# A change to a kernel

A Trainium2 kernel in raw Bass. Each change is traced through the code before it is run; then its result is given, and at the end why.

## The kernel

This version passes the check below. Parts that the changes do not touch are left out, as marked.

~~~python
from contextlib import ExitStack
import concourse.bass as bass
from concourse import mybir
ALU = mybir.AluOpType
ACT = mybir.ActivationFunctionType
AX = mybir.AxisListType
F32 = mybir.dt.float32
F16 = mybir.dt.float16
P = 128
LN_EPS = 1e-5
TOPK_EPS = 1e-20
ACT_SCALE = 64.0
W_SCALE = 64.0
HID_SCALE = 4.0
def flamingo_gated_layer(nc, x, ctx_kv, g_xattn, g_ffn, W, b, gamma, beta,
                         gate_w, w_gate, w_up, w_down, ws_gate, ws_up, ws_down, out):
    B, S, H = x.shape
    V = ctx_kv.shape[1]
    E, _, D = w_gate.shape
    assert S == P and H == P and D == 2 * P
    T = 4
    G = B // T
    TH = T * H
    TV = T * V
    NE = E + 1
    C = D // P
    UNITS = C * NE
    NBUF = 3
    UBUF = 3
    LAG = 2
    assert NE % NBUF == 0 and UNITS % UBUF == 0
    with ExitStack() as stack:
        def sb(name, shape, dt=F32):
            return stack.enter_context(nc.sbuf_tensor(name, shape, dt))
        def ps(name, shape):
            return stack.enter_context(nc.psum_tensor(name, shape, F32))
        def sem(name):
            return stack.enter_context(nc.semaphore(name))
        ident = sb("ident", [P, P])
        w_rows = sb("w_rows", [P, 2 * H])
        w_ctx_T = sb("w_ctx_T", [P, H])
        w_qry_T = sb("w_qry_T", [P, H])
        gain = sb("gain", [P, TH])
        shift = sb("shift", [P, TH])
        g_raw = sb("g_raw", [P, 2])
        g_tanh = sb("g_tanh", [P, 2])
        ffn_gain = sb("ffn_gain", [P, 1])
        first_code = sb("first_code", [P, T, E])
        w_f32 = sb("w_f32", [P, NE, 3, D])
        w_hi = sb("w_hi", [P, NE, 3, D], F16)
        w_lo = sb("w_lo", [P, NE, 3, D], F16)
        gw_f32 = sb("gw_f32", [P, E])
# ... lines 53 to 61 stand in the diff
        mean_x = sb("mean_x", [P, B])
        half_diff = sb("half_diff", [P, B])
        sq_sum = sb("sq_sum", [P, B])
        var_x = sb("var_x", [P, B])
        rstd_x = sb("rstd_x", [P, B])
# ... lines 67 to 81 stand in the diff
        x1 = sb("x1", [P, TH])
        hn = sb("hn", [P, TH])
        logit = sb("logit", [P, T, E])
        top = sb("top", [P, T])
        code = sb("code", [P, T, E])
        best = sb("best", [P, T])
        one1 = sb("one1", [P, T, E])
        logit2 = sb("logit2", [P, T, E])
# ... lines 90 to 95 stand in the diff
        sum_two = sb("sum_two", [P, T])
        weight = sb("weight", [P, T, E])
        silu = sb("silu", [P, UBUF, TH])
        hid = sb("hid", [P, UBUF, TH])
        hid_hi = sb("hid_hi", [P, NBUF, C, TH], F16)
        hid_lo = sb("hid_lo", [P, NBUF, C, TH], F16)
        gate_ps = [ps(f"gate_ps{c}", [P, TH]) for c in range(C)]
        up_ps = [ps(f"up_ps{c}", [P, TH]) for c in range(C)]
# ... lines 104 to 121 stand in the diff
        rstd_ready = sem("rstd_ready")
        xn_ready = sem("xn_ready")
        xT_in_ps = sem("xT_in_ps")
        ctxT_in_ps = sem("ctxT_in_ps")
# ... lines 126 to 135 stand in the diff
        proj_in_ps = sem("proj_in_ps")
        pn_ready = sem("pn_ready")
        x1_ready = sem("x1_ready")
        hn_ready = sem("hn_ready")
        hT_in_ps = sem("hT_in_ps")
        hT_hi_ready = sem("hT_hi_ready")
        hT_lo_ready = sem("hT_lo_ready")
        logit_in_ps = sem("logit_in_ps")
        logit_read = sem("logit_read")
        below_ready = sem("below_ready")
        expo_ready = sem("expo_ready")
        gate_in_ps = sem("gate_in_ps")
        up_in_ps = sem("up_in_ps")
        silu_ready = sem("silu_ready")
        hid_ready = sem("hid_ready")
        hid_hi_ready = sem("hid_hi_ready")
        hid_lo_ready = sem("hid_lo_ready")
        y_in_ps = sem("y_in_ps")
        y_added = sem("y_added")
        stored = sem("stored")
# ... lines 156 to 207 stand in the diff
            def rstd_pow(a, n):
                power(rstd[:, :], var_eps[:, :], T, norm_count(a, n))
            def shifted(a):
                pool.tensor_tensor(xs[:, :], x_all[:, bass.ts(a, TH)], shift[:, :], ALU.add).then_inc(pool_step, 1)
            def residual(a):
# ... lines 213 to 234 stand in the diff
            def body(g, last=False):
# ... lines 236 to 250 stand in the diff
            with pool.Fori(0, G - 1) as g:
                body(g)
# ... lines 253 to 297 stand in the diff
                act.wait_ge(gate_in_ps, u + 1)
                if not isinstance(u, int) or u >= UBUF:
                    act.wait_ge(hid_ready, u - UBUF + 1)
                act.activation(silu[:, b, :], gate_ps[c][:, :], ACT.Silu,
                               scale=1.0 / (ACT_SCALE * W_SCALE)).then_inc(silu_ready, 1)
            def hid_high(g, k, c):
                s = NE * g + k
                u = C * s + c
# ... lines 306 to 321 stand in the diff
            hid_high(0, 0, 0)
            silu_unit(0, 1, 0)
            hid_high(0, 0, 1)
            silu_unit(0, 1, 1)
            hid_high(0, 1, 0)
            def body(g, last=False):
                for k in range(LAG, NE if last else NE + LAG):
                    silu_unit(g, k, 0)
# ... lines 330 to 346 stand in the diff
                body(g)
            body(G - 1, last=True)
        @block.vector
        def _(dve):
            chain = {"base": 0, "n": 0}
            def link(ins):
                chain["n"] += 1
                ins.then_inc(dve_step, 1)
                dve.wait_ge(dve_step, chain["base"] + chain["n"])
            def norm_stats(src, n, mean, var, scale=1.0):
                for t in range(n):
                    ins = dve.bn_stats(stats[:, t, :], src(t))
                link(ins)
                m_even, m_odd = stats[:, 0:n, 1], stats[:, 0:n, 4]
                m2, diff, sq = mean2[:, 0:n], half_diff[:, 0:n], sq_sum[:, 0:n]
                dve.tensor_tensor(m2, m_even, m_odd, ALU.add)
                dve.tensor_tensor(diff, m_even, m_odd, ALU.subtract)
                link(dve.tensor_tensor(sq, stats[:, 0:n, 2], stats[:, 0:n, 5], ALU.add))
                dve.tensor_scalar(mean, m2, 0.5, None, ALU.mult)
                link(dve.tensor_tensor(diff, diff, diff, ALU.mult))
                link(dve.scalar_tensor_tensor(out=sq, in0=diff, scalar=H / 4, in1=sq,
                                              op0=ALU.mult, op1=ALU.add))
                dve.tensor_scalar(var, sq, 1.0 / (H * scale * scale),
                                  LN_EPS / (scale * scale), ALU.mult, ALU.add).then_inc(var_ready, 1)
            def normalise(dst, src, mean, rstd):
                for t in range(T):
                    ins = dve.tensor_scalar(dst[:, tile_cols(t)], src(t), mean(t), rstd(t),
                                            ALU.subtract, ALU.mult)
                return ins
            def x_tile(a):
                return lambda t: x_all[:, bass.ds(a * TH + t * H, H)]
# ... lines 378 to 407 stand in the diff
                normalise(pn, proj_tile, column(mean), column(rstd)).then_inc(pn_ready, 1)
            def stats_x1(a):
                dve.wait_ge(x1_ready, a + 1)
                norm_stats(x1_tile, T, mean[:, :], var_eps[:, :], ACT_SCALE)
            def norm_x1(a):
                dve.wait_ge(rstd_ready, norm_count(a, 1))
                if not (isinstance(a, int) and a == 0):
                    dve.wait_ge(hT_in_ps, a)
                normalise(hn, x1_tile, column(mean), column(rstd)).then_inc(hn_ready, 1)
            def hT_low(a):
                dve.wait_ge(hT_hi_ready, a + 1)
                cols = bass.ts(a, TH)
                dve.tensor_tensor(hT_lo[:, cols], bank_a[:, :], hT_hi[:, cols],
                                  ALU.subtract).then_inc(hT_lo_ready, 1)
            def over(v):
                return v[:, :].unsqueeze(2).to_broadcast([P, T, E])
            def route_pick_first(a):
                dve.wait_ge(logit_in_ps, a + 1)
                dve.tensor_scalar(logit[:, :, :], bank_b[:, 0:T * E].rearrange("p (t e) -> p t e", e=E),
                                  1.0 / (ACT_SCALE * W_SCALE), None, ALU.mult).then_inc(logit_read, 1)
                dve.wait_ge(logit_read, a + 1)
                link(dve.tensor_reduce(top[:, :], logit[:, :, :], AX.X, ALU.max))
                dve.tensor_tensor(below_top[:, :, :], logit[:, :, :], over(top),
                                  ALU.subtract).then_inc(below_ready, 1)
                link(dve.tensor_tensor(code[:, :, :], logit[:, :, :], over(top), ALU.is_ge))
                link(dve.tensor_tensor(code[:, :, :], code[:, :, :], first_code[:, :, :], ALU.mult))
                link(dve.tensor_reduce(best[:, :], code[:, :, :], AX.X, ALU.max))
                link(dve.tensor_tensor(one1[:, :, :], first_code[:, :, :], over(best), ALU.is_equal))
            def route_pick_second():
                link(dve.scalar_tensor_tensor(out=logit2[:, :, :], in0=one1[:, :, :], scalar=-1e30,
                                              in1=logit[:, :, :], op0=ALU.mult, op1=ALU.add))
                link(dve.tensor_reduce(top[:, :], logit2[:, :, :], AX.X, ALU.max))
                link(dve.tensor_tensor(code[:, :, :], logit2[:, :, :], over(top), ALU.is_ge))
                link(dve.tensor_tensor(code[:, :, :], code[:, :, :], first_code[:, :, :], ALU.mult))
                link(dve.tensor_reduce(best[:, :], code[:, :, :], AX.X, ALU.max))
                link(dve.tensor_tensor(one2[:, :, :], first_code[:, :, :], over(best), ALU.is_equal))
                link(dve.tensor_tensor(picked[:, :, :], one1[:, :, :], one2[:, :, :], ALU.add))
            def route_weights(a):
                dve.wait_ge(expo_ready, a + 1)
                dve.tensor_reduce(sum_all[:, :], expo[:, :, :], AX.X, ALU.add)
                link(dve.tensor_tensor(chosen[:, :, :], expo[:, :, :], picked[:, :, :], ALU.mult))
                link(dve.tensor_reduce(sum_two[:, :], chosen[:, :, :], AX.X, ALU.add))
                link(dve.scalar_tensor_tensor(out=sum_two[:, :], in0=sum_all[:, :], scalar=TOPK_EPS,
                                              in1=sum_two[:, :], op0=ALU.mult, op1=ALU.add))
                link(dve.reciprocal(sum_two[:, :], sum_two[:, :]))
                link(dve.tensor_scalar(sum_two[:, :], sum_two[:, :], ffn_gain[:, 0:1], None, ALU.mult))
                link(dve.tensor_tensor(weight[:, :, :], chosen[:, :, :], over(sum_two), ALU.mult))
            def hid_unit(g, k, c):
                u = C * (NE * g + k) + c
                b = (C * k + c) % UBUF
                dve.wait_ge(up_in_ps, u + 1)
                dve.wait_ge(silu_ready, u + 1)
                if not isinstance(u, int) or u >= UBUF:
                    dve.wait_ge(hid_lo_ready, u - UBUF + 1)
                dve.scalar_tensor_tensor(out=hid[:, b, :], in0=up_ps[c][:, :],
                                         scalar=HID_SCALE / (ACT_SCALE * W_SCALE), in1=silu[:, b, :],
                                         op0=ALU.mult, op1=ALU.mult).then_inc(hid_ready, 1)
            def add_y(g, k):
                s = NE * g + k
                dve.wait_ge(y_in_ps, 1 + s + 1)
                dve.wait_ge(y_added, 1 + s)
                if k == 0:
                    ins = dve.scalar_tensor_tensor(out=x_all[:, bass.ts(g, TH)], in0=y_ps[0][:, :],
                                                   scalar=ffn_gain[:, 0:1], in1=x1[:, :], op0=ALU.mult, op1=ALU.add)
                else:
                    for t in range(T):
                        xt = x_tile(g)(t)
                        ins = dve.scalar_tensor_tensor(out=xt, in0=y_ps[k % 2][:, tile_cols(t)],
# ... lines 476 to 555 stand in the diff
                assert chain["n"] == per_body, chain["n"]
            chain["base"], chain["n"] = before + (G - 1) * per_body, 0
            body(G - 1, last=True)
        @block.tensor
# ... lines 560 to 600 stand in the diff
                for t in range(T):
                    ins = pe.transpose(bank_a[:, tile_cols(t)], hn[:, tile_cols(t)], ident[:, :])
                ins.then_inc(hT_in_ps, 1)
            def route_logits(a):
                pe.wait_ge(hT_lo_ready, a + 1)
                for t in range(T):
                    cols = bass.ds(a * TH + t * S, S)
                    o = bank_b[:, tile_cols(t, E)]
                    pe.matmul(o, hT_hi[:, cols], gw_hi[:, :], start=True, stop=False)
                    pe.matmul(o, hT_hi[:, cols], gw_lo[:, :], start=False, stop=False)
                    ins = pe.matmul(o, hT_lo[:, cols], gw_hi[:, :], start=False, stop=True)
                ins.then_inc(logit_in_ps, 1)
            def gate_up(g, k, c):
                s = NE * g + k
                u = C * s + c
                cols = bass.ts(g + k // NE, TH)
                if k == NE and c == 0:
                    pe.wait_ge(hT_lo_ready, g + 2)
                for part, bank, free, done in ((0, gate_ps[c], silu_ready, gate_in_ps),
                                               (1, up_ps[c], hid_ready, up_in_ps)):
                    wh, wl = parts(part, k % NE)
                    if not isinstance(u, int) or u >= C:
                        pe.wait_ge(free, u - 1)
                    pe.matmul(bank[:, :], wh[:, c:D:C], hT_hi[:, cols], start=True, stop=False)
                    pe.matmul(bank[:, :], wh[:, c:D:C], hT_lo[:, cols], start=False, stop=False)
                    pe.matmul(bank[:, :], wl[:, c:D:C], hT_hi[:, cols], start=False,
                              stop=True).then_inc(done, 1)
            def down(g, k):
                s = NE * g + k
                wh, wl = parts(2, k)
                o = y_ps[k % 2]
                pe.wait_ge(hid_lo_ready, C * (s + 1))
                pe.wait_ge(y_added, 1 + (s if k == 0 else s - 1))
                for t in range(T):
                    for c in range(C):
                        hh = hid_hi[:, k % NBUF, c, tile_cols(t)]
                        hl = hid_lo[:, k % NBUF, c, tile_cols(t)]
                        pe.matmul(o[:, tile_cols(t)], hh, wh[:, tile_cols(c, P)], start=(c == 0), stop=False)
                        pe.matmul(o[:, tile_cols(t)], hh, wl[:, tile_cols(c, P)], start=False, stop=False)
                        ins = pe.matmul(o[:, tile_cols(t)], hl, wh[:, tile_cols(c, P)], start=False,
# ... lines 641 to 680 stand in the diff
            body(G - 1, last=True)
_INS = ["x", "ctx_1024", "g_xattn", "g_ffn", "L0_xattn_W", "L0_xattn_b", "L0_xattn_gamma", "L0_xattn_beta",
        "L0_ffn_gate_w", "L0_ffn_w_gate", "L0_ffn_w_up", "L0_ffn_w_down", "L0_ffn_ws_gate", "L0_ffn_ws_up",
        "L0_ffn_ws_down"]
def kernel(**inputs):
    import numpy as _np
# ... lines 687 to 700 left out
~~~

## The check

Each version is built for the chip and then run in the instruction-level simulator with its race detector on. The run must end, and the outputs must be finite and agree with the reference within bounds. A version can fail by a data race, a semaphore race, a deadlock, NaN or inf, wrong values, a read of memory that it has not written, or a refusal by the build. The simulator fills memory that was never written with NaN and refuses most reads of bytes that still belong to an earlier tile. The race detector takes semaphore waits and drains, with what follows from them, as order. Queue order serves between TensorE's matmuls and transposes, except in the row-tile case below; on another engine it does not order a compute instruction's write after an earlier compute instruction's read, whatever the distance. It also counts as data races, when nothing orders them, two engines on one PSUM bank and 32-partition quadrant, reads included; two matmuls from different row tiles of one tiling mode into one bank and quadrant; and two Pool instructions in which different Q7 cores both read or both write the same 16 partitions, the cores being counted from each operand's start partition. A wait on an engine's compute instruction covers its earlier compute instructions. Most reads of SBUF or PSUM bytes last written under another tensor's name are refused, padding included.

## Change 1, to the kernel above

~~~diff
--- before.py
+++ after.py
@@ -53,9 +53,12 @@
         gw_hi = sb("gw_hi", [P, E], F16)
         gw_lo = sb("gw_lo", [P, E], F16)
         x_all = sb("x_all", [P, B * H])
+        expd = sb("expd", [P, B * V])
+        expd_sum = sb("expd_sum", [P, B])
+        query_W = sb("query_W", [P, B * H])
+        ctxW = sb("ctxW", [V + 1, B * H])
         hT_hi = sb("hT_hi", [P, B * S], F16)
         hT_lo = sb("hT_lo", [P, B * S], F16)
-        ctx_in = sb("ctx_in", [V, T, H])
         stats = sb("stats", [P, B, 6])
         mean2 = sb("mean2", [P, B])
         mean = sb("mean", [P, T])
@@ -67,15 +70,15 @@
         var_eps = sb("var_eps", [P, T])
         rstd = sb("rstd", [P, T])
         minus_half = sb("minus_half", [P, B])
+        ctx_in = sb("ctx_in", [V, T, H])
         xn = sb("xn", [P, TH])
         qT = sb("qT", [P, TH])
         cT = sb("cT", [P, TV])
         neg_max = sb("neg_max", [P, T])
         attn = sb("attn", [P, T, V])
-        attn_sum = sb("attn_sum", [P, T])
         attn_rec = sb("attn_rec", [P, T])
         attnT = sb("attnT", [V + 1, TH])
-        ctxW = sb("ctxW", [V + 1, TH])
+        proj = sb("proj", [P, TH])
         pn = sb("pn", [P, TH])
         pg = sb("pg", [P, TH])
         xs = sb("xs", [P, TH])
@@ -90,6 +93,7 @@
         one2 = sb("one2", [P, T, E])
         picked = sb("picked", [P, T, E])
         below_top = sb("below_top", [P, T, E])
+        euler = sb("euler", [P, T, E])
         expo = sb("expo", [P, T, E])
         chosen = sb("chosen", [P, T, E])
         sum_all = sb("sum_all", [P, T])
@@ -104,18 +108,23 @@
         y_ps = [ps(f"y_ps{i}", [P, TH]) for i in range(2)]
         bank_a = ps("bank_a", [P, 512])
         bank_b = ps("bank_b", [P, 512])
-        x_in = sem("x_in")
-        x_rest_in = sem("x_rest_in")
+        score_ps, ctxW_ps, query_ps, w_T_ps = y_ps[0], y_ps[1], gate_ps[0], up_ps[0]
+        x_parts = [(0, T), (T, 4 * T), (4 * T, B)]
+        x_in = [sem(f"x_in{i}") for i in range(len(x_parts))]
         ctx_landed = sem("ctx_landed")
         small_in = sem("small_in")
+        N_SMALL = 5 + 2 * T
         w_chunks = [(0, 1), (1, 3), (3, 6), (6, 9)]
         w_in = [sem(f"w_in{i}") for i in range(len(w_chunks))]
         ident_ready = sem("ident_ready")
         consts_ready = sem("consts_ready")
         tanh_ready = sem("tanh_ready")
         gain_ready = sem("gain_ready")
+        w_scaled = sem("w_scaled")
         w_hi_ready = sem("w_hi_ready")
         w_lo_ready = sem("w_lo_ready")
+        gw_hi_ready = sem("gw_hi_ready")
+        gw_ready = sem("gw_ready")
         dve_step = sem("dve_step")
         pool_step = sem("pool_step")
         var_ready = sem("var_ready")
@@ -126,10 +135,12 @@
         qT_ready = sem("qT_ready")
         cT_ready = sem("cT_ready")
         score_in_ps = sem("score_in_ps")
+        query_in_ps = sem("query_in_ps")
         ctxW_in_ps = sem("ctxW_in_ps")
         max_ready = sem("max_ready")
+        exp_ready = sem("exp_ready")
+        query_ready = sem("query_ready")
         ctxW_ready = sem("ctxW_ready")
-        exp_ready = sem("exp_ready")
         attn_ready = sem("attn_ready")
         attnT_in_ps = sem("attnT_in_ps")
         attnT_ready = sem("attnT_ready")
@@ -156,52 +167,66 @@
         x_d = x.rearrange("b p h -> p b h")
         out_d = out.rearrange("b p h -> p b h")
         ctx_d = ctx_kv.rearrange("b v h -> v b h")
+        w_f32_flat = w_f32[:, :, :, :].rearrange("p e a d -> p (e a d)")
+        w_hi_flat = w_hi[:, :, :, :].rearrange("p e a d -> p (e a d)")
+        assert G == NE - 1
         x_v = x_all[:, :].rearrange("p (b h) -> p b h", h=H)
         block = stack.enter_context(nc.Block())
+        NX = len(x_parts)
         def norm_count(a, n):
-            return n + 2 if isinstance(a, int) and a == 0 else 2 * a + n + 3
+            return NX + 2 * a + n + 1
+        def is_first(a):
+            return isinstance(a, int) and a == 0
         def tile_cols(t, n=H):
             return slice(t * n, (t + 1) * n)
         def parts(t, e):
             return w_hi[:, e, t, :], w_lo[:, e, t, :]
         @block.sync
         def _(sp):
-            sp.dma_start(x_v[:, 0:T, :], x_d[:, 0:T, :]).then_inc(x_in, 16)
+            def load_x(n):
+                lo, hi = x_parts[n]
+                sp.dma_start(x_v[:, lo:hi, :], x_d[:, lo:hi, :]).then_inc(x_in[n], 16)
+            def load_weights(n):
+                lo, hi = w_chunks[n]
+                if lo == 0:
+                    loads = ((0, ws_gate), (1, ws_up), (2, ws_down.rearrange("(p c) h -> p (c h)", c=C)))
+                    for part, src in loads:
+                        sp.dma_start(w_f32[:, 0, part, :], src).then_inc(w_in[n], 16)
+                    return
+                loads = ((0, w_gate, "e h d -> h e d"), (1, w_up, "e h d -> h e d"),
+                         (2, w_down, "e (p c) h -> p e (c h)"))
+                for part, src, order in loads:
+                    sizes = {"c": C} if part == 2 else {}
+                    sp.dma_start(w_f32[:, lo:hi, part, :],
+                                 src[lo - 1:hi - 1].rearrange(order, **sizes)).then_inc(w_in[n], 16)
+            load_x(0)
             sp.dma_start(ctx_in[:, :, :], ctx_d[:, 0:T, :]).then_inc(ctx_landed, 16)
-            sp.dma_start(w_rows[:, :], W).then_inc(small_in, 16)
-            sp.dma_start(g_raw[:, 0:1], g_xattn.partition_broadcast(P)).then_inc(small_in, 16)
-            sp.dma_start(g_raw[:, 1:2], g_ffn.partition_broadcast(P)).then_inc(small_in, 16)
-            sp.dma_start(gw_f32[:, :], gate_w).then_inc(small_in, 16)
-            for t in range(T):
-                sp.dma_start(gain[:, tile_cols(t)], gamma.partition_broadcast(P)).then_inc(small_in, 16)
-                sp.dma_start(shift[:, tile_cols(t)], beta.partition_broadcast(P)).then_inc(small_in, 16)
-                sp.dma_start(ctxW[V:V + 1, tile_cols(t)], b.unsqueeze(0)).then_inc(small_in, 16)
-            sp.dma_start(x_v[:, T:B, :], x_d[:, T:B, :]).then_inc(x_rest_in, 16)
-            def load_ctx(a):
+            load_x(1)
+            load_x(2)
+            for n in range(len(w_chunks)):
+                load_weights(n)
+            with sp.Fori(1, G) as a:
                 sp.wait_ge(ctxT_in_ps, a)
                 sp.dma_start(ctx_in[:, :, :], ctx_d[:, bass.ts(a, T), :]).then_inc(ctx_landed, 16)
             def store(g):
                 sp.wait_ge(y_added, 1 + NE * (g + 1))
                 sp.dma_start(out_d[:, bass.ts(g, T), :], x_v[:, bass.ts(g, T), :]).then_inc(stored, 16)
-            load_ctx(1)
-            with sp.Fori(0, G - 2) as g:
-                load_ctx(g + 2)
+            with sp.Fori(0, G) as g:
                 store(g)
-            store(G - 2)
-            store(G - 1)
             sp.wait_ge(stored, 16 * G)
         @block.gpsimd
         def _(pool):
             pool.memset(ident[:, :], 0.0).then_inc(pool_step, 1)
+            pool.memset(minus_half[:, :], -0.5).then_inc(consts_ready, 1)
+            pool.wait_ge(pool_step, 1)
+            pool.affine_select(out=ident[:, :], in_=ident[:, :], compare_op=ALU.not_equal, fill=1.0,
+                               base=0, pattern=[[-1, P]], channel_multiplier=1).then_inc(ident_ready, 1)
+            pool.memset(attnT[:, :], 1.0).then_inc(consts_ready, 1)
             for e in range(E):
                 last = pool.memset(first_code[:, :, e:e + 1], float(E - e))
             last.then_inc(consts_ready, 1)
-            pool.memset(minus_half[:, :], -0.5).then_inc(consts_ready, 1)
-            pool.memset(attnT[:, :], 1.0).then_inc(consts_ready, 1)
-            pool.wait_ge(consts_ready, 3)
-            pool.wait_ge(pool_step, 1)
-            pool.affine_select(out=ident[:, :], in_=ident[:, :], compare_op=ALU.not_equal, fill=1.0,
-                               base=0, pattern=[[-1, P]], channel_multiplier=1).then_inc(ident_ready, 1)
+            pool.memset(euler[:, :, :], 2.718281828459045).then_inc(consts_ready, 1)
+            pool.wait_ge(consts_ready, 4)
             def power(dst, src, n, count):
                 pool.wait_ge(var_ready, count)
                 pool.tensor_tensor(dst, src, minus_half[:, 0:n], ALU.pow).then_inc(rstd_ready, 1)
@@ -213,22 +238,43 @@
                 pool.wait_ge(pn_ready, a + 1)
                 pool.tensor_tensor(pg[:, :], pn[:, :], gain[:, :], ALU.mult).then_inc(pool_step, 1)
                 pool.wait_ge(pool_step, 3 + 2 * a)
-                if not (isinstance(a, int) and a == 0):
+                if not is_first(a):
                     pool.wait_ge(y_added, 1 + NE * (a - 1) + 1)
                 pool.tensor_tensor(x1[:, :], xs[:, :], pg[:, :], ALU.add).then_inc(x1_ready, 1)
+            def route_exp(a):
+                pool.wait_ge(below_ready, a + 1)
+                pool.tensor_tensor(expo[:, :, :], euler[:, :, :], below_top[:, :, :], ALU.pow).then_inc(expo_ready, 1)
             def hid_low(g, k, c):
                 s = NE * g + k
                 u = C * s + c
                 pool.wait_ge(hid_hi_ready, u + 1)
                 pool.tensor_tensor(hid_lo[:, k % NBUF, c, :], hid[:, (C * k + c) % UBUF, :],
                                    hid_hi[:, k % NBUF, c, :], ALU.subtract).then_inc(hid_lo_ready, 1)
-            power(rstd_x[:, 0:T], var_x[:, 0:T], T, 1)
+            def scale_weights(e):
+                for n, (lo, _) in enumerate(w_chunks):
+                    if e == lo:
+                        pool.wait_ge(w_in[n], 48)
+                flat = w_f32[:, e, :, :].rearrange("p a d -> p (a d)")
+                pool.tensor_scalar(flat, flat, W_SCALE, 1.0, ALU.mult, ALU.mult).then_inc(w_scaled, 1)
+            def weight_low(e):
+                pool.wait_ge(w_hi_ready, e + 1)
+                pool.tensor_tensor(w_lo[:, e, :, :].rearrange("p a d -> p (a d)"),
+                                   w_f32[:, e, :, :].rearrange("p a d -> p (a d)"),
+                                   w_hi[:, e, :, :].rearrange("p a d -> p (a d)"),
+                                   ALU.subtract).then_inc(w_lo_ready, 1)
+            for n, (lo, hi) in enumerate(x_parts):
+                power(rstd_x[:, lo:hi], var_x[:, lo:hi], hi - lo, n + 1)
             pool.wait_ge(gain_ready, 2)
             shifted(0)
+            scale_weights(0)
+            for e in range(1, NE):
+                scale_weights(e)
+                weight_low(e - 1)
+            weight_low(NE - 1)
             rstd_pow(0, 0)
             residual(0)
             rstd_pow(0, 1)
-            power(rstd_x[:, T:B], var_x[:, T:B], B - T, 4)
+            route_exp(0)
             hid_low(0, 0, 0)
             hid_low(0, 0, 1)
             hid_low(0, 1, 0)
@@ -236,15 +282,17 @@
                 for k in range(LAG, NE if last else NE + LAG):
                     hid_low(g, k - 1, 1)
                     if not last:
-                        if k == 6:
+                        if k == 5:
                             rstd_pow(g + 1, 0)
                         if k == 7:
                             rstd_pow(g + 1, 1)
+                        if k == 10:
+                            route_exp(g + 1)
                     hid_low(g, k, 0)
                     if not last:
-                        if k == 4:
+                        if k == 3:
                             shifted(g + 1)
-                        if k == 6:
+                        if k == 5:
                             residual(g + 1)
                 if last:
                     hid_low(g, NE - 1, 1)
@@ -253,45 +301,51 @@
             body(G - 1, last=True)
         @block.scalar
         def _(act):
-            for n, (lo, hi) in enumerate(w_chunks):
-                if lo == 0:
-                    act.dma_start(w_f32[:, 0, 0, :], ws_gate).then_inc(w_in[n], 16)
-                    act.dma_start(w_f32[:, 0, 1, :], ws_up).then_inc(w_in[n], 16)
-                    act.dma_start(w_f32[:, 0, 2, :],
-                                  ws_down.rearrange("(p c) h -> p (c h)", c=C)).then_inc(w_in[n], 16)
-                else:
-                    act.dma_start(w_f32[:, lo:hi, 0, :],
-                                  w_gate[lo - 1:hi - 1].rearrange("e h d -> h e d")).then_inc(w_in[n], 16)
-                    act.dma_start(w_f32[:, lo:hi, 1, :],
-                                  w_up[lo - 1:hi - 1].rearrange("e h d -> h e d")).then_inc(w_in[n], 16)
-                    act.dma_start(w_f32[:, lo:hi, 2, :],
-                                  w_down[lo - 1:hi - 1].rearrange("e (p c) h -> p e (c h)", c=C)).then_inc(w_in[n], 16)
-            act.wait_ge(small_in, 16 * (4 + 3 * T))
+            act.dma_start(w_rows[:, :], W).then_inc(small_in, 16)
+            act.dma_start(g_raw[:, 0:1], g_xattn.partition_broadcast(P)).then_inc(small_in, 16)
+            act.dma_start(g_raw[:, 1:2], g_ffn.partition_broadcast(P)).then_inc(small_in, 16)
+            act.dma_start(gw_f32[:, :], gate_w).then_inc(small_in, 16)
+            for t in range(T):
+                act.dma_start(gain[:, tile_cols(t)], gamma.partition_broadcast(P)).then_inc(small_in, 16)
+                act.dma_start(shift[:, tile_cols(t)], beta.partition_broadcast(P)).then_inc(small_in, 16)
+            act.dma_start(ctxW[V:V + 1, :].rearrange("o (b h) -> o b h", h=H),
+                          b.unsqueeze(0).unsqueeze(0).to_broadcast([1, B, H])).then_inc(small_in, 16)
+            act.wait_ge(small_in, 16 * N_SMALL)
             act.activation(g_tanh[:, :], g_raw[:, :], ACT.Tanh).then_inc(tanh_ready, 1)
-            def evac_T(a):
+            act.mul(gw_hi[:, :], gw_f32[:, :], W_SCALE).then_inc(gw_hi_ready, 1)
+            def evac_qT(a):
                 act.wait_ge(xT_in_ps, a + 1)
-                if not (isinstance(a, int) and a == 0):
-                    act.wait_ge(proj_in_ps, a)
+                if not is_first(a):
+                    act.wait_ge(query_in_ps, a)
                 act.copy(qT[:, :], bank_a[:, :]).then_inc(qT_ready, 1)
+            def evac_cT(a):
                 act.wait_ge(ctxT_in_ps, a + 1)
+                if not is_first(a):
+                    act.wait_ge(ctxW_in_ps, a)
                 act.copy(cT[:, :], bank_b[:, 0:TV]).then_inc(cT_ready, 1)
             def softmax_exp(a):
                 act.wait_ge(max_ready, a + 1)
                 for t in range(T):
-                    ins = act.activation(attn[:, t, :], bank_a[:, tile_cols(t, V)], ACT.Exp,
-                                         bias=neg_max[:, t:t + 1], accum_out=attn_sum[:, t:t + 1])
+                    ins = act.activation(expd[:, bass.ds(a * TV + t * V, V)], score_ps[:, tile_cols(t, V)],
+                                         ACT.Exp, bias=neg_max[:, t:t + 1],
+                                         accum_out=expd_sum[:, bass.ds(a * T + t, 1)])
                 ins.then_inc(exp_ready, 1)
+            def evac_query(a):
+                act.wait_ge(query_in_ps, a + 1)
+                act.copy(query_W[:, bass.ts(a, TH)], query_ps[:, :]).then_inc(query_ready, 1)
+            def weight_high(e):
+                act.wait_ge(w_scaled, e + 1)
+                act.copy(w_hi_flat[:, bass.ts(e, 3 * D)], w_f32_flat[:, bass.ts(e, 3 * D)]).then_inc(w_hi_ready, 1)
             def evac_attnT(a):
                 act.wait_ge(attnT_in_ps, a + 1)
-                if isinstance(a, int) and a == 0:
-                    act.wait_ge(consts_ready, 3)
+                if is_first(a):
+                    act.wait_ge(consts_ready, 4)
+                else:
+                    act.wait_ge(proj_in_ps, a)
                 act.copy(attnT[0:V, :], bank_a[0:V, :]).then_inc(attnT_ready, 1)
             def hT_high(a):
                 act.wait_ge(hT_in_ps, a + 1)
                 act.copy(hT_hi[:, bass.ts(a, TH)], bank_a[:, :]).then_inc(hT_hi_ready, 1)
-            def route_exp(a):
-                act.wait_ge(below_ready, a + 1)
-                act.activation(expo[:, :, :], below_top[:, :, :], ACT.Exp).then_inc(expo_ready, 1)
             def silu_unit(g, k, c):
                 u = C * (NE * g + k) + c
                 b = (C * k + c) % UBUF
@@ -306,16 +360,20 @@
                 act.wait_ge(hid_ready, u + 1)
                 act.wait_ge(y_in_ps, 1 + NE * g + max(k - NBUF + 1, 0))
                 act.copy(hid_hi[:, k % NBUF, c, :], hid[:, (C * k + c) % UBUF, :]).then_inc(hid_hi_ready, 1)
-            evac_T(0)
-            act.wait_ge(w_in[0], 48)
-            act.mul(w_hi[:, 0, :, :], w_f32[:, 0, :, :], W_SCALE).then_inc(w_hi_ready, 1)
-            act.mul(gw_hi[:, :], gw_f32[:, :], W_SCALE).then_inc(w_hi_ready, 1)
-            softmax_exp(0)
+            evac_qT(0)
+            evac_cT(0)
+            def scores_body(a, last=False):
+                softmax_exp(a)
+                if not last:
+                    evac_qT(a + 1)
+                    evac_cT(a + 1)
+                evac_query(a)
+                weight_high(a)
+            with act.Fori(0, G - 1) as a:
+                scores_body(a)
+            scores_body(G - 1, last=True)
+            weight_high(NE - 1)
             evac_attnT(0)
-            for n, (lo, hi) in enumerate(w_chunks[1:]):
-                act.wait_ge(w_in[n + 1], 48)
-                for e in range(lo, hi):
-                    act.mul(w_hi[:, e, :, :], w_f32[:, e, :, :], W_SCALE).then_inc(w_hi_ready, 1)
             hT_high(0)
             silu_unit(0, 0, 0)
             silu_unit(0, 0, 1)
@@ -330,17 +388,11 @@
                     hid_high(g, k - 1, 1)
                     if not last:
                         if k == 3:
-                            evac_T(g + 1)
-                        if k == 5:
                             evac_attnT(g + 1)
+                        if k == 8:
+                            hT_high(g + 1)
                     silu_unit(g, k, 1)
                     hid_high(g, k, 0)
-                    if k == 3:
-                        route_exp(g)
-                        if not last:
-                            softmax_exp(g + 1)
-                    if k == 8 and not last:
-                        hT_high(g + 1)
                 if last:
                     hid_high(g, NE - 1, 1)
             with act.Fori(0, G - 1) as g:
@@ -378,30 +430,33 @@
             def column(v, a=0):
                 return lambda t: v[:, bass.ds(a * T + t, 1)]
             def norm_x(a):
-                if isinstance(a, int) and a == 0:
-                    dve.wait_ge(rstd_ready, 1)
-                else:
+                if not is_first(a):
                     dve.wait_ge(xT_in_ps, a)
                 normalise(xn, x_tile(a), column(mean_x, a), column(rstd_x, a)).then_inc(xn_ready, 1)
             def row_max(a):
                 dve.wait_ge(score_in_ps, a + 1)
-                dve.tensor_reduce(neg_max[:, :], bank_a[:, 0:TV].rearrange("p (t v) -> p t v", v=V),
+                if not is_first(a):
+                    dve.wait_ge(exp_ready, a)
+                dve.tensor_reduce(neg_max[:, :], score_ps[:, 0:TV].rearrange("p (t v) -> p t v", v=V),
                                   AX.X, ALU.max, negate=True).then_inc(max_ready, 1)
             def evac_ctxW(a):
                 dve.wait_ge(ctxW_in_ps, a + 1)
-                dve.tensor_copy(ctxW[0:V, :], bank_b[0:V, :]).then_inc(ctxW_ready, 1)
+                dve.tensor_copy(ctxW[0:V, bass.ts(a, TH)], ctxW_ps[0:V, :]).then_inc(ctxW_ready, 1)
             def attn_div(a):
-                dve.wait_ge(exp_ready, a + 1)
-                link(dve.reciprocal(attn_rec[:, :], attn_sum[:, :]))
-                for t in range(T):
-                    ins = dve.tensor_scalar(attn[:, t, :], attn[:, t, :], attn_rec[:, t:t + 1], None, ALU.mult)
+                if not is_first(a):
+                    dve.wait_ge(attnT_in_ps, a)
+                link(dve.reciprocal(attn_rec[:, :], expd_sum[:, bass.ts(a, T)]))
+                for t in range(T):
+                    ins = dve.tensor_scalar(attn[:, t, :], expd[:, bass.ds(a * TV + t * V, V)],
+                                            attn_rec[:, t:t + 1], None, ALU.mult)
                 ins.then_inc(attn_ready, 1)
             def proj_tile(t):
-                return bank_b[:, tile_cols(t)]
+                return proj[:, tile_cols(t)]
             def x1_tile(t):
                 return x1[:, tile_cols(t)]
             def stats_proj(a):
                 dve.wait_ge(proj_in_ps, a + 1)
+                link(dve.tensor_tensor(proj[:, :], bank_b[:, :], query_W[:, bass.ts(a, TH)], ALU.add))
                 norm_stats(proj_tile, T, mean[:, :], var_eps[:, :])
             def norm_proj(a):
                 dve.wait_ge(rstd_ready, norm_count(a, 0))
@@ -476,80 +531,80 @@
                                                        scalar=weight[:, t, k - 1:k], in1=xt,
                                                        op0=ALU.mult, op1=ALU.add)
                 ins.then_inc(y_added, 1)
-            dve.wait_ge(x_in, 16)
-            norm_stats(x_tile(0), T, mean_x[:, 0:T], var_x[:, 0:T])
+            def stats_x(n):
+                lo, hi = x_parts[n]
+                dve.wait_ge(x_in[n], 16)
+                norm_stats(x_tile(lo // T), hi - lo, mean_x[:, lo:hi], var_x[:, lo:hi])
+            stats_x(0)
+            dve.wait_ge(y_in_ps, 1)
+            dve.tensor_copy(w_ctx_T[:, :], w_T_ps[:, 0:H])
+            dve.tensor_copy(w_qry_T[:, :], w_T_ps[:, H:2 * H]).then_inc(y_added, 1)
+            dve.wait_ge(rstd_ready, 1)
             norm_x(0)
+            stats_x(1)
+            dve.wait_ge(rstd_ready, 2)
+            norm_x(1)
+            row_max(0)
+            evac_ctxW(0)
+            stats_x(2)
+            norm_x(2)
+            dve.wait_ge(rstd_ready, 3)
+            with dve.Fori(1, G - 2) as a:
+                row_max(a)
+                norm_x(a + 2)
+                evac_ctxW(a)
+            for a in (G - 2, G - 1):
+                row_max(a)
+                evac_ctxW(a)
             dve.wait_ge(tanh_ready, 1)
             dve.tensor_scalar(gain[:, :], gain[:, :], g_tanh[:, 0:1], None, ALU.mult).then_inc(gain_ready, 1)
             dve.tensor_scalar(shift[:, :], shift[:, :], g_tanh[:, 0:1], None, ALU.mult).then_inc(gain_ready, 1)
             link(dve.tensor_scalar(ffn_gain[:, :], g_tanh[:, 1:2], 1.0 / (HID_SCALE * W_SCALE), None, ALU.mult))
-            dve.wait_ge(y_in_ps, 1)
-            dve.tensor_copy(w_ctx_T[:, :], y_ps[0][:, 0:H])
-            dve.tensor_copy(w_qry_T[:, :], y_ps[0][:, H:2 * H]).then_inc(y_added, 1)
-            def weight_low(dst, src, high, n):
-                dve.wait_ge(w_hi_ready, n)
-                return dve.scalar_tensor_tensor(out=dst, in0=src, scalar=W_SCALE, in1=high,
-                                                op0=ALU.mult, op1=ALU.subtract)
-            weight_low(w_lo[:, 0, :, :].rearrange("p a d -> p (a d)"), w_f32[:, 0, :, :].rearrange("p a d -> p (a d)"),
-                       w_hi[:, 0, :, :].rearrange("p a d -> p (a d)"), 1).then_inc(w_lo_ready, 1)
-            weight_low(gw_lo[:, :], gw_f32[:, :], gw_hi[:, :], 2).then_inc(w_lo_ready, 1)
-            row_max(0)
-            evac_ctxW(0)
+            dve.wait_ge(gw_hi_ready, 1)
+            dve.scalar_tensor_tensor(out=gw_lo[:, :], in0=gw_f32[:, :], scalar=W_SCALE, in1=gw_hi[:, :],
+                                     op0=ALU.mult, op1=ALU.subtract).then_inc(gw_ready, 1)
+            dve.wait_ge(exp_ready, G)
+            dve.wait_ge(query_ready, G)
             attn_div(0)
             stats_proj(0)
             norm_proj(0)
             stats_x1(0)
             norm_x1(0)
-            for e in range(1, NE):
-                weight_low(w_lo[:, e, :, :].rearrange("p a d -> p (a d)"),
-                           w_f32[:, e, :, :].rearrange("p a d -> p (a d)"),
-                           w_hi[:, e, :, :].rearrange("p a d -> p (a d)"), 2 + e).then_inc(w_lo_ready, 1)
             hT_low(0)
             route_pick_first(0)
             route_pick_second()
-            dve.wait_ge(x_rest_in, 16)
-            norm_stats(x_tile(1), B - T, mean_x[:, T:B], var_x[:, T:B])
             for k in range(LAG):
                 for c in range(C):
                     hid_unit(0, k, c)
-            dve.wait_ge(rstd_ready, norm_count(0, 1) + 1)
             def body(g, last=False):
                 for k in range(LAG, NE + LAG):
                     if k < NE or not last:
                         hid_unit(g, k, 0)
                     if not last:
                         if k == 2:
-                            norm_x(g + 1)
-                        if k == 4:
                             attn_div(g + 1)
-                        if k == 6:
-                            norm_proj(g + 1)
                         if k == 7:
-                            stats_x1(g + 1)
+                            norm_x1(g + 1)
+                        if k == 8:
+                            hT_low(g + 1)
                         if k == 10:
                             route_pick_second()
-                    if k == 4:
+                    if k == 3:
                         route_weights(g)
                     if k < NE or not last:
                         hid_unit(g, k, 1)
                     if not last:
-                        if k == 3:
-                            row_max(g + 1)
-                            evac_ctxW(g + 1)
+                        if k == 4:
+                            stats_proj(g + 1)
                         if k == 5:
-                            stats_proj(g + 1)
-                        if k == 7:
-                            norm_x1(g + 1)
-                        if k == 8:
-                            hT_low(g + 1)
+                            norm_proj(g + 1)
+                        if k == 6:
+                            stats_x1(g + 1)
                         if k == 9:
                             route_pick_first(g + 1)
-                    if k == 4:
-                        add_y(g, 1)
-                    if k != 3:
-                        add_y(g, k - LAG)
+                    add_y(g, k - LAG)
             before = chain["n"]
-            per_body = 27
+            per_body = 28
             with dve.Fori(0, G - 1) as g:
                 chain["base"], chain["n"] = before + g * per_body, 0
                 body(g)
@@ -560,41 +615,52 @@
         def _(pe):
             def transpose_in(a):
                 pe.wait_ge(xn_ready, a + 1)
-                if not (isinstance(a, int) and a == 0):
-                    pe.wait_ge(hT_lo_ready, a)
+                if not is_first(a):
+                    pe.wait_ge(qT_ready, a)
                 for t in range(T):
                     ins = pe.transpose(bank_a[:, tile_cols(t)], xn[:, tile_cols(t)], ident[:, :])
                 ins.then_inc(xT_in_ps, 1)
                 pe.wait_ge(ctx_landed, 16 * (a + 1))
-                if not (isinstance(a, int) and a == 0):
-                    pe.wait_ge(logit_read, a)
+                if not is_first(a):
+                    pe.wait_ge(cT_ready, a)
                 for t in range(T):
                     ins = pe.transpose(bank_b[:, tile_cols(t, V)], ctx_in[:, t, :], ident[0:V, 0:V])
                 ins.then_inc(ctxT_in_ps, 1)
             def scores(a):
                 pe.wait_ge(qT_ready, a + 1)
                 pe.wait_ge(cT_ready, a + 1)
-                for t in range(T):
-                    ins = pe.matmul(bank_a[:, tile_cols(t, V)], qT[:, tile_cols(t)], cT[:, tile_cols(t, V)],
+                if not is_first(a):
+                    pe.wait_ge(exp_ready, a)
+                for t in range(T):
+                    ins = pe.matmul(score_ps[:, tile_cols(t, V)], qT[:, tile_cols(t)], cT[:, tile_cols(t, V)],
                                     start=True, stop=True)
                 ins.then_inc(score_in_ps, 1)
-                for t in range(T):
-                    ins = pe.matmul(bank_b[0:V, tile_cols(t)], cT[:, tile_cols(t, V)], w_ctx_T[:, :],
+                if not is_first(a):
+                    pe.wait_ge(query_ready, a)
+                for t in range(T):
+                    ins = pe.matmul(query_ps[:, tile_cols(t)], qT[:, tile_cols(t)], w_qry_T[:, :],
+                                    start=True, stop=True)
+                ins.then_inc(query_in_ps, 1)
+                if not is_first(a):
+                    pe.wait_ge(ctxW_ready, a)
+                for t in range(T):
+                    ins = pe.matmul(ctxW_ps[0:V, tile_cols(t)], cT[:, tile_cols(t, V)], w_ctx_T[:, :],
                                     start=True, stop=True)
                 ins.then_inc(ctxW_in_ps, 1)
             def transpose_attn(a):
                 pe.wait_ge(attn_ready, a + 1)
+                if not is_first(a):
+                    pe.wait_ge(hT_lo_ready, a)
                 for t in range(T):
                     ins = pe.transpose(bank_a[0:V, tile_cols(t)], attn[:, t, :], ident[:, :])
                 ins.then_inc(attnT_in_ps, 1)
             def project(a):
                 pe.wait_ge(attnT_ready, a + 1)
-                pe.wait_ge(ctxW_ready, a + 1)
-                for t in range(T):
-                    pe.matmul(bank_b[:, tile_cols(t)], attnT[:, tile_cols(t)], ctxW[:, tile_cols(t)],
-                              start=True, stop=False)
-                    ins = pe.matmul(bank_b[:, tile_cols(t)], qT[:, tile_cols(t)], w_qry_T[:, :],
-                                    start=False, stop=True)
+                if not is_first(a):
+                    pe.wait_ge(logit_read, a)
+                for t in range(T):
+                    ins = pe.matmul(bank_b[:, tile_cols(t)], attnT[:, tile_cols(t)],
+                                    ctxW[:, bass.ds(a * TH + t * H, H)], start=True, stop=True)
                 ins.then_inc(proj_in_ps, 1)
             def transpose_h(a):
                 pe.wait_ge(hn_ready, a + 1)
@@ -641,40 +707,44 @@
                                         stop=(c == C - 1))
                 ins.then_inc(y_in_ps, 1)
             pe.wait_ge(ident_ready, 1)
-            pe.wait_ge(small_in, 16 * (4 + 3 * T))
-            pe.transpose(y_ps[0][:, 0:H], w_rows[:, 0:H], ident[:, :])
-            pe.transpose(y_ps[0][:, H:2 * H], w_rows[:, H:2 * H], ident[:, :]).then_inc(y_in_ps, 1)
+            pe.wait_ge(small_in, 16 * N_SMALL)
+            pe.transpose(w_T_ps[:, 0:H], w_rows[:, 0:H], ident[:, :])
+            pe.transpose(w_T_ps[:, H:2 * H], w_rows[:, H:2 * H], ident[:, :]).then_inc(y_in_ps, 1)
             transpose_in(0)
             pe.wait_ge(y_added, 1)
-            scores(0)
+            with pe.Fori(0, G - 1) as a:
+                transpose_in(a + 1)
+                scores(a)
+            scores(G - 1)
+            pe.wait_ge(exp_ready, G)
+            pe.wait_ge(query_ready, G)
+            pe.wait_ge(ctxW_ready, G)
             transpose_attn(0)
             project(0)
             transpose_h(0)
-            pe.wait_ge(w_lo_ready, 1 + NE)
+            pe.wait_ge(gw_ready, 1)
             route_logits(0)
             for k in range(LAG):
+                pe.wait_ge(w_lo_ready, k + 1)
                 for c in range(C):
                     gate_up(0, k, c)
+            pe.wait_ge(w_lo_ready, NE)
             def body(g, last=False):
                 for k in range(LAG, NE + LAG):
                     if k < NE or not last:
                         gate_up(g, k, 0)
                     if not last:
-                        if k == 5:
+                        if k == 4:
                             project(g + 1)
-                        if k == 8:
-                            transpose_h(g + 1)
                         if k == 9:
                             route_logits(g + 1)
                     if k < NE or not last:
                         gate_up(g, k, 1)
                     if not last:
                         if k == 2:
-                            transpose_in(g + 1)
-                        if k == 3:
-                            scores(g + 1)
-                        if k == 4:
                             transpose_attn(g + 1)
+                        if k == 7:
+                            transpose_h(g + 1)
                     down(g, k - LAG)
             with pe.Fori(0, G - 1) as g:
                 body(g)
~~~

### Trace

1. Hunks in order.
 - SBUF: expd, expd_sum, query_W, proj and euler are added; ctxW grows to [V+1, B*H]; attn_sum goes.
 - PSUM aliases: score_ps = y_ps[0], ctxW_ps = y_ps[1], query_ps = gate_ps[0], w_T_ps = up_ps[0].
 - Semaphores: x_in becomes a list of 3; w_scaled, gw_hi_ready, gw_ready, query_in_ps and query_ready are new.
 - `norm_count` becomes NX+2a+n+1.
 - SP loads x, ctx and the weights; ACT loads the small tensors.
 - Pool: constants reordered, 3 powers, route_exp by pow, `scale_weights` and `weight_low`, new slots.
 - ACT: `scores_body` loop over a, containing `weight_high(a)`; new slots in body.
 - DVE: three `stats_x`, a loop of row_max/norm_x/evac_ctxW, the gain block after it, stats_proj adds query_W, per_body 28.
 - PE: loop of transpose_in(a+1)/scores(a), project reads ctxW only, new slots.

2. Shapes. w_chunks ends at 9, so NE = 9 and E = 8; `assert G == NE - 1` gives G = 8, B = 32. The large buffers per partition are w_f32 27648, w_hi and w_lo 13824 each, x_all, query_W and ctxW 16384 each, and hT_hi plus hT_lo 16384. That is 120832 bytes, and the 2 KiB tiles and hid buffers add roughly 50 to 60 KiB. The result stays clear of the roughly 208 KiB limit the Trainium skill gives in its SBUF page. PSUM stays at eight banks, since the new names are aliases.

3. Small loads. N_SMALL = 5 + 8 = 13; ACT issues W, two g_raw, gate_w, eight gain/shift and one bias = 13. The waiters ask for 16*13, the full total, so no partial count passes.

4. Constants on Pool. consts_ready is incremented by minus_half, attnT, first_code's last memset and euler: 4. `pool.wait_ge(consts_ready, 4)` precedes the powers. DVE's later read of first_code follows its rstd_ready waits, so it is ordered.

5. Statistics. var_ready: stats_x gives 1, 2, 3; stats_proj(0) gives 4, and norm_count(0,0) = 3+0+0+1 = 4; stats_x1(0) gives 5 = norm_count(0,1). Is norm_x(2) too early, standing before `dve.wait_ge(rstd_ready, 3)`? It reads rstd_x columns 8..11, inside part (4,16), covered by the wait for 2. norm_x(3), at a = 1, reads 12..15, also there. norm_x(4) comes after the wait for 3. Reuse of sq_sum by stats_x(1) follows the wait for rstd_ready 1, which requires the var op to have finished.

6. First trip of the scores pipeline.
 - PE: w_T transposes, transpose_in(0), y_added 1, then transpose_in(1), which needs xn_ready 2 and qT_ready 1. DVE issues norm_x(0), stats_x(1), norm_x(1) before row_max(0), so xn_ready reaches 2 without needing scores(0).
 - ACT: evac_qT(0), evac_cT(0). PE scores(0) fills score_ps, query_ps and ctxW_ps.
 - DVE row_max(0) gives max_ready 1; ACT softmax_exp(0) gives exp_ready 1.
 - Banks: score_ps is read by DVE, then by ACT after max_ready, then rewritten by PE after exp_ready. query_ps is guarded by query_ready and ctxW_ps by ctxW_ready. bank_a is guarded by qT_ready and bank_b by cT_ready. qT is rewritten only after query_in_ps, cT after ctxW_in_ps. No unordered pair shows here.

7. What follows on ACT in trip 0? evac_qT(1) (qT_ready 2), evac_cT(1) (cT_ready 2), evac_query(0) (query_ready 1), then `weight_high(a)` with a = 0: `act.wait_ge(w_scaled, e + 1)`, so w_scaled must reach 1.

8. Who raises w_scaled? Only Pool's `scale_weights(e)`. Pool's order is: three powers, `pool.wait_ge(gain_ready, 2)`, `shifted(0)`, `scale_weights(0)`. The wait for gain_ready therefore stands ahead of the first scaling. The powers themselves finish, since x_in lands and var_ready reaches 3.

9. Who raises gain_ready? DVE's two tensor_scalar instructions on gain and shift. They now stand after `with dve.Fori(1, G - 2) as a:` and after `for a in (G - 2, G - 1):`, so after row_max(7) and evac_ctxW(7). Can DVE arrive there while ACT stands in weight_high(0)?

10. Middle trips by hand, with ACT held at w_scaled 1. PE has qT_ready 2, cT_ready 2, exp_ready 1, query_ready 1. transpose_in(2) needs xn_ready 3 (norm_x(2) done) and proceeds. scores(1) needs qT_ready 2, exp_ready 1, query_ready 1 and ctxW_ready 1, all met, so score_in_ps = 2. DVE runs row_max(1), with exp_ready 1 met. norm_x(3) waits for xT_in_ps 3, met by transpose_in(2), and evac_ctxW(1) runs.
 PE trip 2: transpose_in(3) waits for qT_ready 3, which evac_qT(2) supplies. That call is in scores_body(1), behind weight_high(0) in ACT's stream. PE stops. DVE at a = 2 waits in row_max(2) for score_in_ps 3, which never comes.

11. The cycle: ACT waits for w_scaled 1 from Pool; Pool waits for gain_ready 2 from DVE; DVE waits for score_in_ps 3 from PE; PE waits for qT_ready 3 from ACT. All four waits are unconditional and each engine's stream is taken in order. No other line increments w_scaled, gain_ready or qT_ready. SP offers no exit: it only loads ctx after ctxT_in_ps, and its later stores need y_added. Timing does not matter, as no schedule can satisfy any member first.

12. Remaining places, briefly. route_exp on Pool reads euler and below_top, both SBUF, legal for GpSimd. `scale_weights` and `weight_low` also touch only SBUF. DVE's proj add reads one PSUM operand (bank_b) and one SBUF operand, legal. per_body rises by one link for stats_proj, 27 to 28. add_y now runs once for each k, after route_weights in the same k = 3 trip; add_y(g,0) at k = 2 uses ffn_gain, not weight. All of this lies behind the hang.

13. Weighing. The accesses before the stall are ordered by the printed waits and no build refusal appears. The four-engine cycle is certain on every schedule, and is met in the second trip of the scores loop before any output is stored. The forecast is a deadlock.

Verdict before the run: it deadlocks (chance of passing: 3 in 100).

### Result

The version deadlocked.

~~~text
DeadlockException: Deadlock detected!
simulate(): machine quiescent with 25 timeline(s) still parked — deadlock:
  core 0 I-137: parked on SemWait { wait: SyncWait { sync_type: semaphore, id: 112, ant_name: Some("gain_ready"), wait_mode: sem_ge_imm, wait_value: Some(2), wait_reg: None }, receive_overhead_ns: 35 }
  core 0 I-1755: parked on SemWait { wait: SyncWait { sync_type: semaphore, id: 125, ant_name: Some("qT_ready"), wait_mode: sem_ge_reg, wait_value: None, wait_reg: Some("PE_tmp_1752") }, receive_overhead_ns: 29 }
[cut]
~~~

## Trying a fix

Steps 9 to 11 found this cycle. The cut message shows I-137 parked on gain_ready for 2 and I-1755 on qT_ready by register. The gain and shift scalings need only tanh_ready, so they must precede DVE's score work; Pool's order can stay.

~~~diff
--- before.py
+++ after.py
@@ -545,4 +545,7 @@
             dve.wait_ge(rstd_ready, 2)
             norm_x(1)
+            dve.wait_ge(tanh_ready, 1)
+            dve.tensor_scalar(gain[:, :], gain[:, :], g_tanh[:, 0:1], None, ALU.mult).then_inc(gain_ready, 1)
+            dve.tensor_scalar(shift[:, :], shift[:, :], g_tanh[:, 0:1], None, ALU.mult).then_inc(gain_ready, 1)
             row_max(0)
             evac_ctxW(0)
@@ -557,7 +560,4 @@
                 row_max(a)
                 evac_ctxW(a)
-            dve.wait_ge(tanh_ready, 1)
-            dve.tensor_scalar(gain[:, :], gain[:, :], g_tanh[:, 0:1], None, ALU.mult).then_inc(gain_ready, 1)
-            dve.tensor_scalar(shift[:, :], shift[:, :], g_tanh[:, 0:1], None, ALU.mult).then_inc(gain_ready, 1)
             link(dve.tensor_scalar(ffn_gain[:, :], g_tanh[:, 1:2], 1.0 / (HID_SCALE * W_SCALE), None, ALU.mult))
             dve.wait_ge(gw_hi_ready, 1)
~~~

ACT raises tanh_ready before evac_qT(0), so DVE raises gain_ready to 2 without a score. Pool still needs var_ready 3, which stats_x(2) gives after row_max(0); trip 0 of PE supplies that, and ACT's wait in weight_high(0) blocks neither. Then w_scaled and w_hi_ready alternate up to 9. No count or space changes. The risk is a fault in the gated body that the hang hid, such as pow accuracy; its 28 links and slots recount cleanly. Chance of passing: 88 in 100.

The patched version passed the check.

The pass confirms that raising gain_ready before `row_max(0)` cures the deadlock, and that the hang hid no second fault that the check sees; the patched version was not run on a chip. "must precede DVE's score work" is too strong: by the code the scalings need only stand ahead of `row_max(2)`, and moving Pool's gain_ready wait and `shifted(0)` behind the weight work also breaks the cycle (not run). DVE's first scores now wait for tanh_ready; nothing else of the change is given up.

## Why change 1 failed

The deciding rule comes from the code: in a ring of in-order streams no wait can be met when each needs an increment that stands behind another wait of the ring.

Before the change no such ring existed. ACT scaled the weights itself after its `w_in` waits, without Pool, and DVE raised gain_ready before row_max(0).

A chip would hang too; the Trainium skill's "Debugging Trainium Hangs" names unsatisfiable semaphore waits as a cause.

The trace in hindsight. The forecast was right. Steps 7 to 11 decided it, and their counts recompute: xn_ready reaches 4, qT_ready stays 2, score_in_ps stays 2.

Step 13's "met in the second trip of the scores loop" fits only DVE's own loop, which starts at a = 1, and is false of the others: ACT blocks in its first trip, at a = 0, and PE in its third, at a = 2.

Step 2 leaves expd out of its sum and estimates the small buffers. V is not printed, so its total was partly a guess. The patched version passed with the same buffers, which settles the space doubt. Its pass also supports the checks of banks and statistics in steps 5 and 6. Step 12's per_body of 28 recounts as 1 + 5 + 4 + 5 + 7 + 6.

To carry over. When work moves to another engine and a pipeline loop begins to wait on it, list every wait ahead of that work in its new stream. Check that none depends, directly or through other engines, on an increment that can be reached only once the loop is past its wait for that work. An increment that stands after the loop is one such case.
